# A change to a kernel

A Trainium2 kernel in raw Bass. Each change is traced through the code before it is run; then its result is given, and at the end why.

## The inputs

The reference program's inputs, by name, type and shape:

~~~text
x: float32 [625, 768]
src: int32 [10000]
dst: int32 [10000]
edge_type_8: int32 [10000]
L0_gnn_W1: float32 [8, 768, 768]
L0_gnn_root1: float32 [768, 768]
L0_gnn_b1: float32 [768]
L0_gnn_W2: float32 [8, 768, 768]
L0_gnn_root2: float32 [768, 768]
L0_gnn_b2: float32 [768]
L0_ffn_posembed: float32 [16, 768]
L0_ffn_pos_w: float32 [768, 768]
L0_ffn_pos_b: float32 [768]
L0_ffn_gate_w: float32 [768, 768]
L0_ffn_gate_b: float32 [768]
L0_ffn_eg_w: float32 [16, 384, 768]
L0_ffn_eu_w: float32 [16, 384, 768]
L0_ffn_ed_w: float32 [16, 768, 768]
L0_ffn_sg_w: float32 [768, 1536]
L0_ffn_su_w: float32 [768, 1536]
L0_ffn_sd_w: float32 [1536, 768]
L0_ffn_ln_g: float32 [768]
L0_ffn_ln_b: float32 [768]
L0_ffn_m1_w: float32 [768, 768]
L0_ffn_m1_b: float32 [768]
L0_ffn_m2_w: float32 [768, 768]
L0_ffn_m2_b: float32 [768]
~~~

## The kernel

This version passes the check below. Parts that the changes do not touch are left out, as marked.

~~~python
import math
from contextlib import ExitStack
import concourse.bass as bass
import concourse.mybir as mybir
F32 = mybir.dt.float32
BF16 = mybir.dt.bfloat16
I32 = mybir.dt.int32
U32 = mybir.dt.uint32
ALU = mybir.AluOpType
ACT = mybir.ActivationFunctionType
AX_X = mybir.AxisListType.X
TOK, D = 625, 768
NREL, NEDGE = 8, 10000
NEXP, KTOP = 16, 384
SI = 2 * D
TP = 125
NT = TOK // TP
P = 128
KD = D // P
KK = KTOP // P
# ... lines 21 to 26 left out
HALF = D // 2
# ... lines 28 to 31 left out
TOK_HALVES = [(0, 313), (313, 312)]
# ... lines 33 to 88 left out
class Turn:
    def __init__(self, units, streams, first, earlier=None, times=1):
# ... lines 91 to 97 left out
        kinds = {"units": [True] * self.n, "minima": [s != FLIP for s in stages],
                 "moves": [s not in (0, FLIP) for s in stages], "sums": self.shared}
        self.below = {kind: [sum(flags[0:u]) for u in range(self.n + 1)] for kind, flags in kinds.items()}
        self.base = {kind: 0 if earlier is None else earlier.base[kind] + times * earlier.below[kind][earlier.n]
# ... lines 102 to 142 left out
def shares(view, turn, u):
    dim = next(d for d in range(1, len(view.shape)) if view.shape[d] > 1)
    eighths = 3 if u >= turn.streams else 2 if u in turn.joint else 6 if turn is REGULAR and u in turn.free else 4
# ... lines 146 to 183 left out
def build(nc, x, src, dst, etype, gnn, ffn, out):
    y_dram = nc.dram_tensor("messages_dram", (TOK * NREL, D), F32, kind="Internal").ap()
    cinv_dram = nc.dram_tensor("inverse_count_dram", (TOK * NREL, 1), F32, kind="Internal").ap()
    x1_dram = nc.dram_tensor("residual_dram", (TOK, D), F32, kind="Internal").ap()
# ... lines 188 to 191 left out
    with ExitStack() as whole:
# ... lines 193 to 200 left out
        h_tok = keep("h_tok", [TP, NT, D])
        h_feat = keep("h_feat", [P, KD, TOK])
        xs = keep("xs", [P, 2, KD, TP])
        feat = keep("feat", [TP, NT * D])
        gate_w = keep("gate_w", [P, KD, D])
        gate_b = keep("gate_b", [1, D])
        gate_loaded = whole.enter_context(nc.semaphore("gate_loaded"))
        m1_loaded = whole.enter_context(nc.semaphore("m1_loaded"))
        graph(nc, x, src, dst, etype, gnn, ffn, tiles, chunks, y_dram, cinv_dram, x1_dram, ident, neg_ident, ones, zeros,
              pe_t, pe_now, h_tok, h_feat, xs, feat, gate_w, gate_b, gate_loaded)
        y_tok = keep("y_tok", [TP, NT, D])
        experts(nc, ffn, chunks, ident, neg_ident, ones, zeros, pe_t, pe_now, h_tok, h_feat, xs, feat, y_tok, gate_w,
# ... lines 213 to 219 left out
def normalise(dve, link, rows, result, stats, mean_var, rstd, eps, std_asked, std_ready):
    for t in range(NT):
        for half in range(2):
            dve.bn_stats(stats[:, t, half, :], rows[:, t, half * HALF:(half + 1) * HALF])
# ... lines 224 to 243 left out
def settle(engine, waits_over):
    engine.sem_inc(waits_over, 1)
# ... lines 246 to 249 left out
def take_tile(act, h_feat, slot, t):
    return act.copy(h_feat[:, :, t * TP:(t + 1) * TP].rearrange("p (a b) c -> p a b c", a=2),
                    slot[:, :, 0:3 * TP].rearrange("p a (b c) -> p a b c", c=TP))
def normalise_tile(dve, link, row, result, stats, mean_var, rstd, eps, asked, answered):
    for half in range(2):
        last = dve.bn_stats(stats[:, half, :], row[:, half * HALF:(half + 1) * HALF])
# ... lines 256 to 265 left out
def graph(nc, x, src, dst, etype, gnn, ffn, tiles, chunks, y_dram, cinv_dram, x1_dram, ident, neg_ident, ones, zeros, pe_t,
          pe_now, h_tok, h_feat, xs, feat, gate_w, gate_b, gate_loaded):
    with ExitStack() as ctx:
        def sb(name, shape, dt=F32):
            return ctx.enter_context(nc.sbuf_tensor(f"{name}_g", shape, dt))
        def sem(name):
            return ctx.enter_context(nc.semaphore(f"{name}_g"))
# ... lines 273 to 277 left out
        x_tok = sb("x_tok", [TP, NT, D])
# ... lines 279 to 286 left out
        w_rel = [sb(f"w_rel_{j}", [P, KD, D]) for j in range(2)]
        root_w = sb("root_w", [P, KD, D])
        root_b = sb("root_b", [1, D])
# ... lines 290 to 307 left out
        rows = sb("rows", [EC, 2 * NT, D])
# ... lines 309 to 315 left out
        pos_e, pos_b, counts = feat[0:NEXP, 0:D], feat[0:1, D:2 * D], feat[0:NREL, 2 * D:2 * D + TOK]
        pe_rows = feat[0:NEXP, 3 * D:4 * D].rearrange("p (a b) -> p a b", a=2)
# ... lines 318 to 322 left out
        ps_pos = slots[0][:, 0, HALF:HALF + KD * NEXP].rearrange("p (k e) -> p k e", e=NEXP)
        ps_logit = slots[1][0:NEXP, :, 0:HALF]
# ... lines 325 to 354 left out
        def spans_of(engine):
            before = 0
            for t in range(NT):
                first = engine.value_load(spans[0:1, 0, t:t + 1], min_val=0, max_val=NCP - NB)
                count = engine.value_load(spans[0:1, 1, t:t + 1], min_val=1, max_val=NCP // NB)
                yield t, first, count, before
                before = before + count
# ... lines 362 to 365 left out
        def _(sync):
# ... lines 367 to 381 left out
            def store_and_load(layer, turn):
                w_by_rel = gnn[layer][0].rearrange("r (k p) n -> r p k n", p=P)
                for j in range(2):
                    sync.wait_ge(act_took[layer], turn * NT + (4 if j == 0 else 6))
                    settle(sync, stores_sent)
                    sync.wait_ge(dve_took[layer], turn * NT + (3 if j == 0 else 6))
                    settle(sync, stores_sent)
# ... lines 389 to 403 left out
            for layer in range(len(gnn)):
# ... lines 405 to 413 left out
                for n in range(2 * NT):
                    j, t = n // NT, n % NT
                    sync.wait_ge((act_took, dve_took)[n % 2][layer], LAST * NT + (n // 2 + 2))
                    settle(sync, stores_sent)
# ... lines 418 to 432 left out
        def _(pool):
            def scale(t):
# ... lines 435 to 437 left out
                pool.tensor_tensor(xs[:, t % 2, :, :], h_feat[:, :, t * TP:(t + 1) * TP],
# ... lines 439 to 459 left out
            with pool.Fori(0, NC // GU) as turn:
                pool.tensor_copy(seg_now[:, :], seg_idx[:, bass.ds(turn * GU, GU)]).then_inc(pool_link, 1)
                pool.wait_ge(pool_link, turn * 2 + 3)
                settle(pool, settled)
# ... lines 464 to 472 left out
            for layer in range(len(gnn)):
                for j in range(2):
                    pool.wait_ge(y_stored[layer][j], 16 * (LAST + 1))
                    settle(pool, settled)
                pool.wait_ge(last_stored[layer], 16 * 2 * NT)
                settle(pool, settled)
# ... lines 479 to 481 left out
                for t, _, count, before in spans_of(pool):
                    with pool.Fori(0, count) as turn:
                        for j in range(NB):
                            pool.wait_ge(idx_copied[layer], (before + turn) * NB + (j + 1))
                            settle(pool, idx_seen)
# ... lines 487 to 497 left out
        def _(pe):
# ... lines 499 to 504 left out
            def message(layer, turn, j, t, count_chunks=None):
# ... lines 506 to 511 left out
                for half in range(2):
                    cols = slice(half * HALF, (half + 1) * HALF)
                    for k in range(KD):
                        last = pe.matmul(slots[2 + n % 2][0:TP, half, 0:HALF], h_feat[:, k, t * TP:(t + 1) * TP],
# ... lines 516 to 518 left out
                    if count_chunks is not None and n < COUNTING:
# ... lines 520 to 527 left out
            def root(layer, t):
                for half in range(2):
                    cols = slice(half * HALF, (half + 1) * HALF)
                    for k in range(KD):
                        pe.matmul(slots[t % 4][0:TP, half, 0:HALF], h_feat[:, k, t * TP:(t + 1) * TP],
                                  root_w[:, k, cols], start=(k == 0), stop=False)
            def gate(t, slot):
                pe.wait_ge(xs_made, t + 1)
                for half in range(2):
                    cols = slice(half * HALF, (half + 1) * HALF)
                    pe.matmul(slot[0:TP, half, 0:HALF], ones[0:1, 0:TP], gate_b[0:1, cols], start=True, stop=False)
                    for k in range(KD):
                        last = pe.matmul(slot[0:TP, half, 0:HALF], xs[:, t % 2, k, :], gate_w[:, k, cols],
# ... lines 541 to 547 left out
            def pos_logits():
                pe.wait_ge(pos_copied, 1)
                for half in range(2):
                    cols = slice(half * HALF, (half + 1) * HALF)
# ... lines 552 to 581 left out
            for layer in range(len(gnn)):
# ... lines 583 to 608 left out
                for t, _, count, before in spans_of(pe):
                    slot = slots[t % 4]
                    with pe.Fori(0, count) as turn:
                        for j in range(NB):
                            pe.wait_ge(row_got[layer][j], (before + turn) * 16 + 16)
                            pe.wait_ge(hot_ready[layer], (before + turn) * NB + (j + 1))
                            for half in range(2):
                                last = pe.matmul(slot[0:TP, half, 0:HALF], hot[:, j, :],
                                                 rows[:, j, half * HALF:(half + 1) * HALF], start=False, stop=False)
                            last.then_inc(chunk_done[layer], 1)
                    for half in range(2):
                        last = pe.matmul(slot[0:TP, half, 0:HALF], ones[0:1, 0:TP],
                                         root_b[0:1, half * HALF:(half + 1) * HALF], start=False, stop=True)
# ... lines 622 to 648 left out
        def take(engine, copy, layer, turn, n):
# ... lines 650 to 652 left out
            copy(y_out[j][:, t, :].rearrange("p (a b) -> p a b", a=2),
                 slots[2 + n % 2][0:TP, :, 0:HALF]).then_inc((act_took, dve_took)[n % 2][layer], 1)
        @block.scalar
        def _(act):
            def take_features(n, t):
                act.wait_ge(turned[n], t + 1)
                take_tile(act, h_feat, slots[t % 4], t).then_inc(feat_taken[n], 1)
# ... lines 660 to 662 left out
            def take_gate(t, slot):
                for half in range(2):
                    act.wait_ge(gated, 2 * t + half + 1)
                    act.copy(gate_columns(feat, t, half),
                             slot[0:TP, half, 0:HALF].rearrange("p (b x) -> p b x", b=BLK)).then_inc(gate_taken, 1)
# ... lines 668 to 672 left out
            for layer in range(len(gnn)):
# ... lines 674 to 677 left out
                if layer == 0:
                    for t in range(NT):
# ... lines 680 to 684 left out
                        act.activation(h_tok[:, t, :].rearrange("p (a b) -> p a b", a=2), slots[t % 4][0:TP, :, 0:HALF],
# ... lines 686 to 702 left out
        def _(dve):
# ... lines 704 to 755 left out
            def residual(t):
                dve.wait_ge(summed[1], t + 1)
                row = x_tok[:, t, :].rearrange("p (a b) -> p a b", a=2)
                link(dve.tensor_tensor(row, slots[t % 4][0:TP, :, 0:HALF], row, ALU.add))
# ... lines 760 to 770 left out
            for layer in range(len(gnn)):
# ... lines 772 to 789 left out
                for t, first, count, before in spans_of(dve):
                    with dve.Fori(0, count) as turn:
                        for j in range(NB):
                            dve.wait_ge(chunk_done[layer], (before + turn) * NB + (j + 1))
# ... lines 794 to 816 left out
def experts(nc, ffn, chunks, ident, neg_ident, ones, zeros, pe_t, pe_now, h_tok, h_feat, xs, feat, y_tok, gate_w, gate_b,
            m1_loaded):
    with ExitStack() as ctx:
        def sb(name, shape, dt=F32):
            return ctx.enter_context(nc.sbuf_tensor(name, shape, dt))
        def sem(name):
            return ctx.enter_context(nc.semaphore(name))
        TURNS = [(t, 0, KK) for t in range(NT - 1)] + [(NT - 1, 0, KK - 1), (NT - 1, KK - 1, KK)]
        NTURN, NGU, NHALF = len(TURNS), KD * len(TOK_HALVES), 2 * NT
        SP = SI // KTOP
        SPF = SP // 2
        SGU = KK * len(TOK_HALVES)
        PIECE = 2 * SGU + NHALF
        PIECES = 2 * NHALF
        NSET, NKEPT = 3, 2
        AHEAD = NT - 1
        NIN, NEARLY, NLATE = NTURN + 2 * NGU, 2 * AHEAD, NHALF - 2 * AHEAD
        PER_TURN = NIN + 2 * NHALF
# ... lines 835 to 837 left out
        LOOP_BASE = SECOND_IN + NIN + NLATE
        LAST_BASE = LOOP_BASE + (NEXP - 3) * PER_TURN
        LAST_IN = LAST_BASE + NHALF + PIECE
        CLOSE_BASE = LAST_IN + NIN + NHALF
        END_BASE = CLOSE_BASE + PIECE
        assert PER_TURN % 2 == SECOND_BASE % 2 == SECOND_IN % 2 == LOOP_BASE % 2 == LAST_IN % 2 == END_BASE % 2 == 0
        assert (SPF, SP) == (2, 4)
        PAUSED = 3 * KK * HALF
        EXPS = SORTED + 2
        INVERT = EXPS + NT + 3
        SCALE = INVERT + 1
        BEGIN = SCALE + NT - 1
        def is_set(e, t):
            return t < AHEAD and not (isinstance(e, int) and e == 0)
        def before(e, of_expert, of_piece):
            done = SPF if not isinstance(e, int) or e < NEXP - 2 else SPF + 1 if e == NEXP - 2 else SP
            return e * of_expert + done * of_piece
        def before_piece(q, of_expert, of_piece):
            return (0 if q < SPF else NEXP - 2 if q == SPF else NEXP - 1) * of_expert + q * of_piece
# ... lines 857 to 862 stand in the diff
        pay_side = sb("pay_side", [TP, 2 * NT * KTOP // 2])
        pay_top = sb("pay_top", [TP, NT * JOINED])
        h_mixed = h_tok[:, :, :].rearrange("p t d -> p (t d)")
        h_places = h_mixed.rearrange("p (i b t) -> p i b t", b=BLK, t=NT)
        neg_max = sb("neg_max", [TP, NT])
        exp_sum = sb("exp_sum", [TP, NT])
        table = sb("table", [TP, 1])
        mlp_in = sb("mlp_in", [TP, NT, KTOP])
        u_feat = sb("u_feat", [P, KK, TOK])
        up_act = sb("up_act", [P, 2, TOK_HALVES[0][1]])
        hid = sb("hid", [P, KD, TOK])
        y_part = u_feat[:, :, :].rearrange("p k c -> p (k c)")[0:TP, 0:D].rearrange("p (h x) -> p h x", h=2)
        third_rest = u_feat[:, :, :].rearrange("p k c -> p (k c)")[0:TP, D:D + RUN * NT // 2]
        third = mlp_in[:, :, :].rearrange("p t x -> p (t x)")
        third_key = third[:, 0:RUN * NT].rearrange("p (i t) -> p i t", t=NT)
        third_pays = [part.rearrange("p (i t) -> p i t", t=NT)
                      for part in (third[:, RUN * NT:RUN * NT + RUN * NT // 2], third_rest[:, :])]
        mask_ps = ctx.enter_context(nc.psum_tensor("mask_ps", [P, NMASK * MASK], F32))
        slot_ps = ctx.enter_context(nc.psum_tensor("slot_ps", [P, 2 * BANK], F32))
        slots = [slot_ps[:, j * BANK:(j + 1) * BANK] for j in range(2)]
        last_keys = key_top[:, :].rearrange("p (j t) -> p j t", t=NT)
        last_pays = pay_top[:, :].rearrange("p (j t) -> p j t", t=NT)
        gu_loaded, down_loaded, loads_sent = sem("gu_loaded"), sem("down_loaded"), sem("loads_sent")
        filled, emptied = sem("filled"), sem("emptied")
        xs_ready, pe_now_ready, feat_ready = sem("xs_ready"), sem("pe_now_ready"), sem("feat_ready")
        hid_ready, y_added = sem("hid_ready"), sem("y_added")
        primed, seeded, maxed, minned, mask_made = (sem("primed"), sem("seeded"), sem("maxed"), sem("minned"),
                                                    sem("mask_made"))
        bias_set, bias_ready, slots_primed = sem("bias_set"), sem("bias_ready"), sem("slots_primed")
        kept_keys, kept_pays = sem("kept_keys"), sem("kept_pays")
        pay_copied, moved, pays_done, pay_set = sem("pay_copied"), sem("moved"), sem("pays_done"), sem("pay_set")
        pays_added, pays_taken = sem("pays_added"), sem("pays_taken")
        sort_waits, pool_waits = sem("sort_waits"), sem("pool_waits")
        max_ready, exp_ready, inv_ready = sem("max_ready"), sem("exp_ready"), sem("inv_ready")
        weighted, u_ready = sem("weighted"), sem("u_ready")
        block = ctx.enter_context(nc.Block())
        def in_banks(view):
            if len(view.shape) != 3 or view.shape[1] % 2 or columns(view) <= BANK:
                return view
            return view.rearrange("p (two r) x -> p two r x", two=2)
        def part_in_banks(view, turn, u):
            s, part, parts = turn.units[u]
            if s == APART:
                quarters = view.rearrange("p n (two x) -> p n two x", two=2)
                half = quarters.shape[3] // 2
                return quarters[:, :, :, part * half:part * half + half]
            view = part_of(view, part, parts)
            return view if s < JOIN else in_banks(view)
        def fewer(view, turn, u):
            part = turn.units[u][1]
            rows = view[:, part * 128:min(part * 128 + 128, JOINED - RUN), :]
            return rows.rearrange("p (two r) x -> p two r x", r=64)
        def compared(turn, u):
            s, part, parts = turn.units[u]
            first, second = pair((feat if s == 0 else key)[:, :], key_top[:, :], STAGES[s])
            if s == FLIP:
                second = third_key[:, ::-1, :]
# ... lines 920 to 995 left out
        gate_parts = [[4 * HALF, 3 * HALF]] * NHALF
        def mixed_parts(nk, nf):
            return [[KK * TOK_HALVES[0][1]] * (nk // KK)] * (2 * nf * len(TOK_HALVES))
        def down_parts(nf):
            return [[KK * HALF] * (nf // KK)] * NHALF
# ... lines 1001 to 1007 left out
        asked_late += [asked(n % 2 == 1, parts) for n, parts in enumerate(mixed_parts(KK, KD))]
# ... lines 1009 to 1014 left out
        REGULAR.free = {u for u in range(REGULAR.n) if u not in weigh_at
                        and all(work is nothing for work, _ in asking.get(u, []))}
        @block.sync
        def _(sync):
            by_exp = {n: ffn[n].rearrange("e (k p) n -> e p k n", p=P) for n in ("eg_w", "eu_w", "ed_w")}
            by_piece = {n: ffn[n].rearrange("(k p) (q n) -> q p k n", p=P, n=KTOP) for n in ("sg_w", "su_w")}
            by_piece["sd_w"] = ffn["sd_w"].rearrange("(q k p) n -> q p k n", p=P, k=KK)
            def load(to, dram, n, loaded):
                sync.dma_start(to, dram[bass.ds(n, 1)].rearrange("a p k n -> p (a k) n")).then_inc(loaded, 16)
            def load_piece(q, gu_free, down_free):
                if gu_free is not None:
                    sync.wait_ge(filled, gu_free)
                    settle(sync, loads_sent)
                load(w_exp[:, :, 0:KTOP], by_piece["sg_w"], q, gu_loaded)
                load(w_exp[:, :, KTOP:2 * KTOP], by_piece["su_w"], q, gu_loaded)
                if down_free is not None:
                    sync.wait_ge(filled, down_free)
                    settle(sync, loads_sent)
                load(w_piece_down[:, :, :], by_piece["sd_w"], q, down_loaded)
            def load_expert(e, gu_free, down_free):
                sync.wait_ge(filled, gu_free)
                settle(sync, loads_sent)
                load(w_exp[:, 0:KK, :], by_exp["eg_w"], e, gu_loaded)
                load(w_exp[:, KK:2 * KK, :], by_exp["eu_w"], e, gu_loaded)
                sync.wait_ge(filled, down_free)
                settle(sync, loads_sent)
                load(w_exp[:, :, :], by_exp["ed_w"], e, down_loaded)
            load_piece(0, None, None)
            load_piece(1, OPEN_BASE + 2 * SGU, SECOND_BASE)
            load_expert(0, SECOND_BASE + NEARLY + 2 * SGU, SECOND_IN + NIN)
            with sync.Fori(1, NEXP - 2) as e:
                base = LOOP_BASE + (e - 1) * PER_TURN + NHALF
                load_expert(e, base, base + (NEARLY + NIN))
            sync.wait_ge(feat_ready, NEXP * NHALF)
            settle(sync, loads_sent)
            sync.dma_start(gate_w[:, :, :], chunks(ffn["m1_w"])).then_inc(m1_loaded, 16)
# ... lines 1051 to 1057 stand in the diff
                pe.wait_ge(emptied, n - 1)
            def turn_tile(n, bank, e, t, first, last_k, part):
                pe.wait_ge(u_ready, e * NT + (t + 1))
                room(n)
                for k in range(first, last_k):
                    last = pe.transpose(slots[bank][:, (k - first) * TP:(k - first + 1) * TP],
                                        mlp_in[:, t, k * P:(k + 1) * P], ident[0:TP, 0:TP])
                last.then_inc(filled, 1)
            def mixed(n, bank, ins, nk, weight, first, count, inputs, loads, part):
                if part == 0:
                    if inputs is not None:
                        pe.wait_ge(emptied, inputs)
                    if loads is not None:
                        pe.wait_ge(gu_loaded, loads * 32)
                    room(n)
                for k in range(part * KK, part * KK + KK):
                    last = pe.matmul(slots[bank][:, 0:count], weight(bank, k), ins[:, k, first:first + count],
                                     start=(k == 0), stop=(k == nk - 1))
                if part == nk // KK - 1:
                    last.then_inc(filled, 1)
            def gate(n, bank, e, t, half, part):
                cols = slice(half * HALF, (half + 1) * HALF)
                slot = slots[bank][0:TP, 0:HALF]
                if part == 0:
                    pe.wait_ge(xs_ready, e * NT + (t + 1))
                    room(n)
                    if is_set(e, t):
                        pe.wait_ge(bias_set, (e - 1) * NEARLY + (2 * t + half + 1))
                    else:
                        pe.matmul(slot, ones[0:1, 0:TP], gate_b[0:1, cols], start=True, stop=False)
                for k in range(part * KK, part * KK + KK):
                    last = pe.matmul(slot, xs[:, t % 2, k, :], gate_w[:, k, cols], start=False, stop=(k == KD - 1),
                                     skip_group_check=is_set(e, t))
                if part == 1:
                    last.then_inc(filled, 1)
            def down(n, bank, t, half, nf, down_w, loads, hids, part):
                if part == 0:
                    if hids is not None:
                        pe.wait_ge(hid_ready, hids + 1)
                        pe.wait_ge(down_loaded, loads * 16)
# ... lines 1098 to 1104 stand in the diff
                return [(gate, (base + n, n % 2, e, t, half), parts) for n, (t, half, parts) in
                        enumerate(halves_of(gate_parts, tiles))]
            def hiddens(base, inputs, ins, nk, nf, weight, loads):
                places = [(f, first, count, side) for f in range(nf) for first, count in TOK_HALVES for side in range(2)]
                return [(mixed, (base + n, side, ins, nk, weight(f), first, count, inputs if n == 0 else None,
                                 loads if n == 0 else None), parts)
                        for n, ((f, first, count, side), parts) in enumerate(zip(places, mixed_parts(nk, nf)))]
            def downs(base, nf, down_w, loads, hids):
                return [(down, (base + n, n % 2, t, half, nf, down_w, loads, hids if n == 0 else None), parts)
                        for n, (t, half, parts) in enumerate(halves_of(down_parts(nf)))]
            def expert_in(e, base):
                turns = [(turn_tile, (base + n, n % 2, e, *place), parts)
                         for n, (place, parts) in enumerate(zip(TURNS, turn_parts))]
                return turns + hiddens(base + NTURN, base + NTURN, u_feat, KK, KD,
# ... lines 1119 to 1131 stand in the diff
            def now(products):
                for work, args, parts in products:
                    for part in range(len(parts)):
                        work(*args, part)
            def sort(turn, i, todo):
                for u in range(turn.n):
                    if results(turn, u)[1] is None:
                        pe.wait_ge(maxed, turn.done("units", i, u + 1))
                    else:
                        pe.wait_ge(minned, turn.done("minima", i, u + 1))
                    for operand, mask in mask_pieces(turn, u):
                        last = pe.matmul(mask, neg_ident[0:TP, 0:TP], operand, start=False, stop=True, skip_group_check=True)
                    last.then_inc(mask_made, 1)
                    do(todo.get(u, []))
            pe.sem_inc(filled, PIECES)
            for first in range(0, NMASK * MASK, BANK):
                last = pe.matmul(mask_ps[0:TP, first:first + BANK], zeros[0:1, 0:TP], zeros[0:1, :], start=True, stop=True)
            last.then_inc(primed, 1)
            for half in range(2):
                pe.matmul(slots[half], zeros[0:1, 0:P], zeros[0:1, :], start=True, stop=True)
                last = pe.matmul(slots[half][0:TP, 0:HALF], ones[0:1, 0:TP], gate_b[0:1, half * HALF:(half + 1) * HALF],
                                 start=True, stop=True)
            last.then_inc(slots_primed, 1)
            sort(OPENING, 0, beside(OPENING, gate_products(1, PIECES) + piece(0, OPEN_BASE), 0, 1, OPENING.n - 6))
            sort(REGULAR, 1, beside_all(
                REGULAR, gate_products(2, SECOND_BASE, range(AHEAD)) + piece(1, SECOND_BASE + NEARLY),
                expert_in(0, SECOND_IN) + gate_products(2, SECOND_IN + NIN, range(AHEAD, NT)), 0))
            with pe.Fori(2, NEXP - 1) as i:
                base = LOOP_BASE + (i - 2) * PER_TURN
                sort(REGULAR, i, beside_all(
                    REGULAR, expert_out(i - 2, base) + gate_products(i + 1, base + NHALF, range(AHEAD)),
                    expert_in(i - 1, base + (NHALF + NEARLY))
                    + gate_products(i + 1, base + (NHALF + NEARLY + NIN), range(AHEAD, NT)), 0))
            sort(REGULAR, NEXP - 1, beside_all(
                REGULAR, expert_out(NEXP - 3, LAST_BASE) + 2 * [PAUSE] + piece(2, LAST_BASE + NHALF),
                [PAUSE] + expert_in(NEXP - 2, LAST_IN) + [PAUSE] + expert_out(NEXP - 2, LAST_IN + NIN), 0))
# ... lines 1168 to 1174 stand in the diff
                if not (isinstance(e, int) and e == 0):
                    pool.wait_ge(xs_ready, e * NT)
                pool.tensor_copy(pe_now[:, :], pe_t[:, :, bass.ds(e, 1)].rearrange("p k a -> p (k a)")).then_inc(pe_now_ready, 1)
                pool.wait_ge(pe_now_ready, e + 1)
            def scale(e, t):
                if not (isinstance(e, int) and e == 0 and t < 2):
                    pool.wait_ge(feat_ready, e * NHALF + 2 * max(t - 1, 0))
                pool.tensor_tensor(xs[:, t % 2, :, :], h_feat[:, :, t * TP:(t + 1) * TP],
                                   pe_now[:, :].rearrange("p (k a) -> p k a", a=1).to_broadcast([P, KD, TP]),
                                   ALU.mult).then_inc(xs_ready, 1)
            def hidden(base, n, f, first, count):
                pool.wait_ge(emptied, base + (2 * n + 2))
                pool.tensor_tensor(hid[:, f, first:first + count], hid[:, f, first:first + count],
                                   up_act[:, n % 2, 0:count], ALU.mult).then_inc(hid_ready, 1)
            def add_to_y(n, t, half):
                cols = slice(half * HALF, (half + 1) * HALF)
                pool.wait_ge(emptied, n + 1)
                pool.tensor_tensor(y_tok[:, t, cols], y_tok[:, t, cols], y_part[:, half, :], ALU.add).then_inc(y_added, 1)
            def gate_products(e, tiles=range(NT)):
                return [(scale, (e, t + 2), parts) if half == 1 and t + 2 < NT else (nothing, (), parts)
                        for t, half, parts in halves_of(gate_parts, tiles)]
            def hiddens(base, nk, nf):
                places = [(f, first, count, side) for f in range(nf) for first, count in TOK_HALVES for side in range(2)]
                return [(hidden, (base, n // 2, f, first, count), parts) if side == 1 else (nothing, (), parts)
                        for n, ((f, first, count, side), parts) in enumerate(zip(places, mixed_parts(nk, nf)))]
            def downs(base, nf):
                return [(add_to_y, (base + n, t, half), parts) for n, (t, half, parts) in enumerate(halves_of(down_parts(nf)))]
            def expert_in(base):
                return [(nothing, (), parts) for parts in turn_parts] + hiddens(base + NTURN, KK, KD)
            def expert_out(base):
                return downs(base, KD)
            def piece(base):
                return hiddens(base, KD, KK) + [PAUSE] + downs(base + 2 * SGU, KK)
            def now(products):
                for work, args, _ in products:
                    work(*args)
            def add_pays(turn, i, u):
                pool.wait_ge(pays_done, turn.done("units", i, turn.needs[u]))
                pool.wait_ge(pays_taken, turn.done("sums", i, turn.needs[u]))
# ... lines 1214 to 1216 left out
            def take_pays(turn, i, u):
                first, second = [shares(side, turn, u)[1].bitcast(I32) for side in payloads(turn, u)[0:2]]
                pool.wait_ge(moved, turn.done("moves", i, u + 1))
                pool.wait_ge(pays_added, turn.done("sums", i, u + 1))
                pool.tensor_tensor(second, shares(pay_was(turn, u), turn, u)[1].bitcast(I32), first,
                                   ALU.subtract).then_inc(pays_taken, 1)
            def keep_pays(turn, i, u):
                pool.wait_ge(pays_done, turn.done("units", i, u))
                pool.wait_ge(pays_taken, turn.done("sums", i, u))
                settle(pool, pool_waits)
# ... lines 1227 to 1233 left out
            def features_sorted(turn, i, u):
                pool.wait_ge(pays_done, turn.done("units", i, u))
                pool.wait_ge(pays_taken, turn.done("sums", i, u))
            def sort(turn, i, todo):
                for u in range(turn.n):
# ... lines 1239 to 1246 left out
                    if turn is REGULAR and u in weigh_at:
# ... lines 1248 to 1259 left out
                    scale(e, t)
            pool.memset(y_tok[:, :, :], 0.0).then_inc(y_added, 1)
            pool.wait_ge(y_added, 1)
            pool.sem_inc(hid_ready, 1)
            pool.sem_inc(pe_now_ready, 1)
            pool.sem_inc(xs_ready, NT)
            begin_gate(1)
            sort(OPENING, 0, beside(OPENING, gate_products(1) + piece(OPEN_BASE), 2, 1, OPENING.n - 6))
            begin_gate(2)
            sort(REGULAR, 1, beside_all(REGULAR, gate_products(2, range(AHEAD)) + piece(SECOND_BASE + NEARLY),
                                        expert_in(SECOND_IN) + gate_products(2, range(AHEAD, NT)), 2))
            with pool.Fori(2, NEXP - 1) as i:
                base = LOOP_BASE + (i - 2) * PER_TURN
                begin_gate(i + 1)
                sort(REGULAR, i, beside_all(
                    REGULAR, expert_out(base) + gate_products(i + 1, range(AHEAD)),
                    expert_in(base + (NHALF + NEARLY)) + gate_products(i + 1, range(AHEAD, NT)), 2))
            sort(REGULAR, NEXP - 1, beside_all(REGULAR, expert_out(LAST_BASE) + 2 * [PAUSE]
# ... lines 1278 to 1286 stand in the diff
        def _(act):
            def turned(n, bank, ys, t, first, last):
                if t == 0:
                    act.wait_ge(y_added, ys + 1)
                act.wait_ge(filled, n + 1)
                act.copy(u_feat[:, first:last, t * TP:(t + 1) * TP],
                         slots[bank][:, 0:(last - first) * TP].rearrange("p (k c) -> p k c", c=TP)).then_inc(emptied, 1)
            def mixed(n, bank, pair_n, hids, f, first, count):
                act.wait_ge(filled, n + 1)
                if bank == 0:
                    act.wait_ge(hid_ready, hids + max(pair_n, 1))
                    act.activation(hid[:, f, first:first + count], slots[0][:, 0:count], ACT.Silu).then_inc(emptied, 1)
                else:
                    act.copy(up_act[:, pair_n % 2, 0:count], slots[1][:, 0:count]).then_inc(emptied, 1)
            def set_bias(n, bank, half):
                act.wait_ge(emptied, n - 1)
                act.copy(slots[bank][0:TP, 0:HALF], bias_rows[:, half * HALF:(half + 1) * HALF]).then_inc(bias_set, 1)
            def with_biases(products):
                if products[0][0] is take_feat:
# ... lines 1306 to 1308 left out
                for n, (work, args, parts) in enumerate(products):
                    later = products[n + 2] if n + 2 < len(products) else None
                    if later is not None and later[0] is take_feat and is_set(*later[1][2:4]):
# ... lines 1312 to 1317 left out
            def take_feat(n, bank, e, t, half):
                act.wait_ge(filled, n + 1)
# ... lines 1320 to 1324 left out
                act.copy(gate_columns(feat, t, half),
                         slots[bank][0:TP, 0:HALF].rearrange("p (b x) -> p b x", b=BLK)).then_inc(feat_ready, 1)
                act.wait_ge(feat_ready, e * NHALF + (2 * t + half + 1))
                act.sem_inc(emptied, 1)
            def summed(n, bank, ys, t, half):
                act.wait_ge(filled, n + 1)
                act.wait_ge(y_added, ys + max(2 * t + half, 1))
                act.copy(y_part[:, half, :], slots[bank][0:TP, 0:HALF]).then_inc(emptied, 1)
# ... lines 1333 to 1335 left out
            def hiddens(base, nk, nf, hids):
                places = [(f, first, count) for f in range(nf) for first, count in TOK_HALVES for _ in range(2)]
                return [(mixed, (base + n, n % 2, n // 2, hids, *place), parts)
                        for n, (place, parts) in enumerate(zip(places, mixed_parts(nk, nf)))]
            def downs(base, nf, ys):
                return [(summed, (base + n, n % 2, ys, t, half), parts)
                        for n, (t, half, parts) in enumerate(halves_of(down_parts(nf)))]
            def expert_in(e, base):
                turns = [(turned, (base + n, n % 2, before(e, NHALF, NHALF), *place), parts)
                         for n, (place, parts) in enumerate(zip(TURNS, turn_parts))]
                return turns + hiddens(base + NTURN, KK, KD, before(e, NGU, SGU))
            def expert_out(e, base):
                return downs(base, KD, before(e, NHALF, NHALF))
            def piece_in(q, base):
                return hiddens(base, KD, KK, before_piece(q, NGU, SGU))
            def piece_out(q, base):
                return downs(base + 2 * SGU, KK, before_piece(q, NHALF, NHALF))
            def piece(q, base):
                return piece_in(q, base) + [PAUSE] + piece_out(q, base)
            def now(products):
                for work, args, _ in products:
                    work(*args)
# ... lines 1358 to 1364 left out
            def seed(turn, i, u):
# ... lines 1366 to 1371 left out
                if u >= NMASK or turn is not OPENING:
                    act.wait_ge(pays_done, turn.done("units", i, 0) + (u - NMASK + 1))
                act.copy(seed_of(turn, u), compared(turn, u)[0]).then_inc(seeded, 1)
            def copy_pays(turn, i, u):
# ... lines 1376 to 1379 left out
                act.wait_ge(pays_taken, turn.done("sums", i, turn.needs[u]))
# ... lines 1381 to 1397 left out
            def sort(turn, i, todo, following=None):
                for u in range(turn.n):
                    if u + 1 < turn.n:
                        seed(turn, i, u + 1)
                    if turn is not CLOSING and u == 0:
                        if turn is REGULAR:
                            act.wait_ge(kept_pays, i * NKEPT)
                        preset(0)
                        if turn is REGULAR:
                            act.wait_ge(pays_done, turn.done("units", i, 0))
                        preset(1)
                    if turn is not CLOSING and u == 1:
# ... lines 1410 to 1414 left out
                    if turn is REGULAR and u == exps_at[0] - 1:
                        act.activation(table[:, :], ident[0:TP, 0:1], ACT.Exp)
                    if turn is REGULAR and u in exps_at:
# ... lines 1418 to 1420 left out
                    if turn is REGULAR and SCALE <= u < SCALE + NT:
# ... lines 1422 to 1428 left out
            act.wait_ge(slots_primed, 1)
            for half in range(2):
                act.copy(bias_rows[:, half * HALF:(half + 1) * HALF], slots[half][0:TP, 0:HALF]).then_inc(bias_ready, 1)
            act.wait_ge(bias_ready, 2)
            act.sem_inc(emptied, PIECES)
            sort(OPENING, 0, beside(OPENING, with_biases(gate_products(1, PIECES) + piece(0, OPEN_BASE)), 1, 1,
                                    OPENING.n - 6), REGULAR)
            sort(REGULAR, 1, beside_all(
                REGULAR, with_biases(gate_products(2, SECOND_BASE, range(AHEAD)) + piece(1, SECOND_BASE + NEARLY)),
                with_biases(expert_in(0, SECOND_IN) + gate_products(2, SECOND_IN + NIN, range(AHEAD, NT))), 1), REGULAR)
            with act.Fori(2, NEXP - 1) as i:
                base = LOOP_BASE + (i - 2) * PER_TURN
                sort(REGULAR, i, beside_all(
                    REGULAR, with_biases(expert_out(i - 2, base) + gate_products(i + 1, base + NHALF, range(AHEAD))),
                    with_biases(expert_in(i - 1, base + (NHALF + NEARLY))
                                + gate_products(i + 1, base + (NHALF + NEARLY + NIN), range(AHEAD, NT))), 1), REGULAR)
            sort(REGULAR, NEXP - 1, beside_all(
                REGULAR, expert_out(NEXP - 3, LAST_BASE) + 2 * [PAUSE] + piece(2, LAST_BASE + NHALF),
# ... lines 1447 to 1458 stand in the diff
        def _(dve):
            def larger_keys(turn, i, u):
                s, part, _ = turn.units[u]
                dve.wait_ge(seeded, turn.done("units", i, u + 1))
                if s == JOIN:
                    if turn is not OPENING:
                        dve.wait_ge(mask_made, turn.done("units", i, SORTED + 1))
                elif s > 0:
                    dve.wait_ge(mask_made, turn.done("units", i, turn.needs[u]))
                elif turn is not OPENING:
                    dve.wait_ge(maxed, turn.done("units", i, 0))
                    dve.wait_ge(minned, turn.done("minima", i, 0))
                if s == FLIP or (s == 0 and turn is not OPENING):
                    dve.wait_ge(kept_keys, i)
                dve.tensor_tensor(results(turn, u)[0], seed_of(turn, u), compared(turn, u)[1],
                                  ALU.max).then_inc(maxed, 1)
            def smaller_keys(turn, i, u):
                smaller, seed, second = results(turn, u)[1], seed_of(turn, u), compared(turn, u)[1]
                if smaller is None:
# ... lines 1478 to 1482 left out
            def first_pays(turn, i, u):
# ... lines 1484 to 1486 left out
                if s == 0:
                    dve.wait_ge(pay_set, i * NSET + (part + 2))
                    settle(dve, sort_waits)
                    row_b = part_of(pair(h_mixed, None, STAGES[0])[1], part, parts)
                    dve.copy_predicated(first, mask_of(turn, u), row_b)
                elif s == FLIP:
                    dve.wait_ge(pays_done, turn.done("units", i, turn.needs[u]))
                    dve.wait_ge(pays_taken, turn.done("sums", i, turn.needs[u]))
                    dve.wait_ge(kept_pays, i * NKEPT)
                    settle(dve, sort_waits)
                    dve.copy_predicated(larger, mask_of(turn, u), second).then_inc(pays_done, 1)
                else:
                    dve.wait_ge(pay_copied, turn.done("moves", i, u + 1))
                    if turn.shared[u]:
                        dve.wait_ge(pays_added, turn.done("sums", i, u + 1))
                    settle(dve, sort_waits)
                    dve.copy_predicated(larger, mask_of(turn, u), second).then_inc(moved, 1)
            def second_pays(turn, i, u):
# ... lines 1505 to 1510 left out
                elif s != FLIP:
# ... lines 1512 to 1517 left out
                    settle(dve, sort_waits)
# ... lines 1519 to 1525 left out
            def sort(turn, i, following):
                for u in range(1, turn.streams):
                    if turn is REGULAR and u == INVERT:
# ... lines 1529 to 1535 left out
                    if turn is REGULAR and u == SORTED + 1:
# ... lines 1537 to 1569 left out
def output(nc, ffn, tiles, chunks, ident, ones, x1_dram, y_tok, m1, m1_loaded, out):
    with ExitStack() as ctx:
        def sb(name, shape, dt=F32):
            return ctx.enter_context(nc.sbuf_tensor(f"{name}_o", shape, dt))
        def sem(name):
            return ctx.enter_context(nc.semaphore(f"{name}_o"))
        m2 = sb("m2", [P, KD, D])
# ... lines 1577 to 1579 left out
        m2_b = sb("m2_b", [1, D])
        x1 = sb("x1", [TP, NT, D])
        yn = sb("yn", [TP, NT, D])
# ... lines 1583 to 1607 left out
        def _(dve):
# ... lines 1609 to 1615 left out
            for t in range(NT):
                dve.wait_ge(second_done, t + 1)
                dve.tensor_tensor(yn[:, t, :].rearrange("p (a b) -> p a b", a=2), slots[t % 2][0:TP, :, 0:HALF],
# ... lines 1619 to 1633 left out
        def _(pe):
# ... lines 1635 to 1651 left out
            for t in range(NT):
                if t >= 2:
                    pe.wait_ge(added, t - 1)
                for half in range(2):
                    cols = slice(half * HALF, (half + 1) * HALF)
                    pe.matmul(slots[t % 2][0:TP, half, 0:HALF], ones[0:1, 0:TP], m2_b[0:1, cols], start=True, stop=False)
                    for f in range(KD):
                        last = pe.matmul(slots[t % 2][0:TP, half, 0:HALF], hid[:, f, t * TP:(t + 1) * TP], m2[:, f, cols],
                                         start=False, stop=(f == KD - 1))
                last.then_inc(second_done, 1)
FFN_NAMES = ["posembed", "pos_w", "pos_b", "gate_w", "gate_b", "eg_w", "eu_w", "ed_w", "sg_w", "su_w", "sd_w",
             "ln_g", "ln_b", "m1_w", "m1_b", "m2_w", "m2_b"]
def kernel(**inputs):
# ... lines 1665 to 1671 left out
    out = nc.dram_tensor("out", (TOK, D), F32, kind="ExternalOutput").ap()
# ... lines 1673 to 1676 left out
~~~

## The check

Each version is built for the chip and then run in the instruction-level simulator with its race detector on. The run must end, and the outputs must be finite and agree with the reference within bounds. A version can fail by a data race, a semaphore race, a deadlock, NaN or inf, wrong values, a read of memory that it has not written, or a refusal by the build. The simulator fills memory that was never written with NaN and refuses most reads of bytes that still belong to an earlier tile.

## Change 1, to the kernel above

~~~diff
--- before.py
+++ after.py
@@ -857,6 +857,8 @@
         bias_rows = sb("bias_rows", [TP, D])
         w_exp = sb("w_exp", [P, KD, D])
         w_piece_down = sb("w_piece_down", [P, KK, D])
+        NFIRST = KD - 2
+        first_rows = h_feat[:, :, :].rearrange("p k c -> p (k c)")[:, 0:NFIRST * D].rearrange("p (k n) -> p k n", n=D)
         key = sb("key", [TP, NT * D])
         key_top = sb("key_top", [TP, NT * JOINED])
         pay = sb("pay", [TP, NT * D])
@@ -1051,7 +1053,15 @@
             load_piece(2, LAST_BASE + NHALF, LAST_BASE + NHALF)
             load_expert(NEXP - 2, LAST_BASE + NHALF + 2 * SGU, LAST_IN + NIN)
             load_piece(3, CLOSE_BASE, CLOSE_BASE)
-            load_expert(NEXP - 1, CLOSE_BASE + 2 * SGU, END_BASE + NIN)
+            sync.wait_ge(filled, CLOSE_BASE + 2 * SGU)
+            settle(sync, loads_sent)
+            load(w_exp[:, 0:KK, :], by_exp["eg_w"], NEXP - 1, gu_loaded)
+            load(w_exp[:, KK:2 * KK, :], by_exp["eu_w"], NEXP - 1, gu_loaded)
+            sync.dma_start(first_rows, by_exp["ed_w"][NEXP - 1, :, 0:NFIRST, :]).then_inc(down_loaded, 16)
+            sync.wait_ge(filled, END_BASE)
+            settle(sync, loads_sent)
+            sync.dma_start(w_piece_down[:, 0:KD - NFIRST, :], by_exp["ed_w"][NEXP - 1, :, NFIRST:KD, :]).then_inc(
+                down_loaded, 16)
         @block.tensor
         def _(pe):
             def room(n):
@@ -1098,7 +1108,7 @@
                     room(n)
                 for f in range(part * KK, part * KK + KK):
                     last = pe.matmul(slots[bank][0:TP, 0:HALF], hid[:, f, t * TP:(t + 1) * TP],
-                                     down_w[:, f, half * HALF:(half + 1) * HALF], start=(f == 0), stop=(f == nf - 1))
+                                     down_w(f)[:, half * HALF:(half + 1) * HALF], start=(f == 0), stop=(f == nf - 1))
                 if part == nf // KK - 1:
                     last.then_inc(filled, 1)
             def gate_products(e, base, tiles=range(NT)):
@@ -1119,13 +1129,16 @@
                                        lambda f: lambda bank, k: w_exp[:, bank * KK + k, f * P:(f + 1) * P],
                                        before(e, 1, 1) + 1)
             def expert_out(e, base):
-                return downs(base, KD, w_exp, before(e, 1, 1) + 1, before(e, NGU, SGU) + NGU)
+                return downs(base, KD, lambda f: w_exp[:, f, :], before(e, 1, 1) + 1, before(e, NGU, SGU) + NGU)
+            def last_out(e, base):
+                return downs(base, KD, lambda f: first_rows[:, f, :] if f < NFIRST else w_piece_down[:, f - NFIRST, :],
+                             before(e, 1, 1) + 2, before(e, NGU, SGU) + NGU)
             def piece_in(q, base):
                 return hiddens(base, None, h_feat, KD, KK,
                                lambda f: lambda bank, k: w_exp[:, k, bank * KTOP + f * P:bank * KTOP + (f + 1) * P],
                                before_piece(q, 1, 1) + 1)
             def piece_out(q, base):
-                return downs(base + 2 * SGU, KK, w_piece_down, before_piece(q, 1, 1) + 1,
+                return downs(base + 2 * SGU, KK, lambda f: w_piece_down[:, f, :], before_piece(q, 1, 1) + 1,
                              before_piece(q, NGU, SGU) + SGU)
             def piece(q, base):
                 return piece_in(q, base) + [PAUSE] + piece_out(q, base)
@@ -1168,7 +1181,7 @@
             sort(CLOSING, NEXP, beside(CLOSING, piece_in(3, CLOSE_BASE), 0, 1, CLOSING.n - 3))
             now(piece_out(3, CLOSE_BASE))
             now(expert_in(NEXP - 1, END_BASE))
-            now(expert_out(NEXP - 1, END_BASE + NIN))
+            now(last_out(NEXP - 1, END_BASE + NIN))
         @block.gpsimd
         def _(pool):
             def set_pe(e):
@@ -1278,9 +1291,11 @@
                                                + piece(LAST_BASE + NHALF), [PAUSE] + expert_in(LAST_IN) + [PAUSE] + expert_out(LAST_IN + NIN), 2))
             sort(CLOSING, NEXP, beside(CLOSING, hiddens(CLOSE_BASE, KD, KK), 2, 1, CLOSING.n - 3))
             features_sorted(CLOSING, NEXP, CLOSING.n)
+            adds = downs(CLOSE_BASE + 2 * SGU, KK)
             for t in range(NT):
                 weigh(NEXP - 1, t)
-            now(downs(CLOSE_BASE + 2 * SGU, KK))
+                now(adds[t:t + 1])
+            now(adds[NT:])
             now(expert_in(END_BASE))
             now(expert_out(END_BASE + NIN))
         @block.scalar
@@ -1447,12 +1462,14 @@
                 [PAUSE] + expert_in(NEXP - 2, LAST_IN) + [PAUSE] + expert_out(NEXP - 2, LAST_IN + NIN), 1), CLOSING)
             sort(CLOSING, NEXP, beside(CLOSING, piece_in(3, CLOSE_BASE), 1, 1, CLOSING.n - 3))
             keys_sorted(CLOSING, NEXP, NEXP - 1, CLOSING.n)
+            sums = piece_out(3, CLOSE_BASE)
             for t in range(NT):
                 exponentials(NEXP - 1, t)
-            now(piece_out(3, CLOSE_BASE))
+                now(sums[t:t + 1])
             act.wait_ge(inv_ready, NEXP)
             for t in range(NT):
                 scale(NEXP - 1, t)
+                now(sums[NT + t:NT + t + 1])
             now(expert_in(NEXP - 1, END_BASE))
             now(expert_out(NEXP - 1, END_BASE + NIN))
         @block.vector
~~~

### Trace

1. The hunks in order.
 - Buffers: `NFIRST = KD - 2 = 4`; `first_rows` is a view of `h_feat`, flat columns 0 to 4*768 = 3072 of KD*TOK = 3750, shaped [128, 4, 768].
 - Sync: the last `load_expert` is split. Gate and up go to `w_exp` as before; four down chunks go to `first_rows` and two to `w_piece_down[:, 0:2, :]`, each adding 16 to `down_loaded`.
 - PE: `down_w` becomes a function of f; `last_out` is new, with load count `before(e,1,1) + 2`.
 - Pool: the adds of piece 3 are interleaved with `weigh`.
 - Act: the sums of piece 3 are interleaved with `exponentials` and `scale`.

2. Shapes and space. 3072 <= 3750, so the slice is in range, and splitting 3072 with n=768 gives k=4. `h_feat` is a `keep` tensor [P, KD, TOK], so "p k c -> p (k c)" is contiguous. No allocation grows. `by_exp["ed_w"]` is "e k-split" [e, p, k, n]; `[NEXP - 1, :, 0:4, :]` is [128, 4, 768] with a contiguous last dim, matching the destination. The second DMA is [128, 2, 768] into `w_piece_down` [P, KK=3, D]. Both are fp32 to fp32 on the SP queue, without a cast. Each is 512 or 256 runs over 16 engines, far below the 65,535 descriptors of the Trainium skill's DMA page.

3. Constants: KD=6, KK=3, NT=5, SGU=6, NGU=12, NHALF=10, SP=4, PIECE=2*6+10=22, NTURN=6, NIN=30. END_BASE = CLOSE_BASE+22. `filled` starts at PIECES=20, and product n needs `filled` n+1 to be done; `filled >= N` therefore means products before N are complete.

4. Who still reads `h_feat` when `first_rows` is written? The gate condition is `filled >= CLOSE_BASE + 12`. PE's readers of `h_feat` are `piece_in`, whose `ins` is `h_feat`; the last is piece_in(3, CLOSE_BASE), products CLOSE_BASE to CLOSE_BASE+11. All twelve have incremented at +12. After that, `expert_in` uses `u_feat` and downs use `hid`. The other reader is Pool's `scale`, which forms `xs` from `h_feat`. The last `begin_gate`/`gate_products(i + 1)` is for i up to NEXP-2, so expert 15; its scales run inside the Fori.

5. Is Pool's last `scale` ordered before the write? PE's `gate` for tile t waits `xs_ready >= e*NT + t + 1`, and every gate product for expert 15 precedes LAST_BASE. So `filled` past LAST_BASE implies all scales done. Sync has also waited `feat_ready >= NEXP*NHALF` earlier. Any writer of `h_feat` was `take_tile` and kin in `graph`, long finished. `output` receives `y_tok`, `x1_dram`, and not `h_feat`. Other uses of `h_feat` in left-out lines of `experts` are not visible. The printed lines show Pool's calls of `weigh` and the payload source views on `h_mixed`, which comes from `h_tok`, a different tensor. Closed on the printed lines.

6. Partition count: `h_feat` has P=128 partitions, and the DMA writes all of them. Good.

7. Is `gate_w` affected? It was reloaded with m1 under `m1_loaded`; unchanged.

8. `w_piece_down` write: sync waits `filled >= END_BASE` = CLOSE_BASE+22, after piece_out(3), products +12 to +21, the last readers of `w_piece_down`. The first write by load_piece(3) was waited by PE through `down_loaded` in `down`, so WAW is ordered through `filled`. Closed.

9. `w_exp` for expert 15: the gate condition +12 is unchanged. The old `ed_w` load had to wait for `END_BASE + NIN` because it overwrote `w_exp`; the new target removes that need.

10. `down_loaded` counts. Loads before: pieces 0..3 (4) plus experts 0..14 (15) = 19, in an order. `before(15,1,1)` = 15 + 4 = 19. The old wait was (19+1)*16 = 320; now (19+2)*16 = 336, and two DMAs bring 19*16 + 32 = 336. Only the full total meets it. Could the new early DMA satisfy an earlier wait? The first_rows DMA is issued at `filled >= CLOSE_BASE+12`. PE's wait for piece 3 is `before_piece(3,1,1)+1` = 15+3+1 = 19, so 19*16 = 304, in `down` at part 0 of product +12, directly after product +11.

11. Follow that. At this moment load_piece(3)'s down load is the 19th, issued at `filled >= CLOSE_BASE` on the `w_piece_down` DMA. If it is not complete, `down_loaded` can hold 288 plus some share. The new DMA adds 16 to the same semaphore, issued when `filled` = CLOSE_BASE+12, with PE still to wait for 304. Nothing on sync waits for `down_loaded` between. So PE's wait for 304 can be met by a mixture: the 19th and 20th DMAs are both in flight on one semaphore.

12. Is there something that makes the 19th complete before the 20th is issued? The sync waits are `wait_ge(filled, CLOSE_BASE)` and then `filled >= CLOSE_BASE + 12`. `filled` +12 comes from `mixed`, which waits `gu_loaded`, not `down_loaded`. The printed load_piece order is sg_w, su_w on `gu_loaded`, then sd_w on `down_loaded`. PE waiting on `gu_loaded` says nothing about sd_w: the Trainium skill's DMA page states that DMA completion is not FIFO per issuing engine, and that two DMAs in flight on one semaphore can fill each other's count.

13. Does the passing code have such an overlap? There, each next `down_loaded` DMA was issued only behind `down_free`, a `filled` value that includes products of the previous down load: load_expert(15) waited `END_BASE + NIN`, after piece_out(3), whose `down` waited for 304. load_piece(3) waits `filled >= CLOSE_BASE`, after expert_out(14) at LAST_IN+NIN..+NHALF, which waited for 288. Load_expert(14)'s down at LAST_IN+NIN follows piece_out(2). So every earlier pair is ordered through PE's wait; the new first_rows DMA is the only one issued before its predecessor is consumed.

14. And gu_loaded: two loads share 32, always waited for both. The last two downs likewise: 320 and 336, waited only at 336; the second is issued after END_BASE, which follows the 304 wait. Fine.

15. Pool's reorder: add n waits `emptied >= n+1` and act's sums. `summed` waits `y_added >= ys + max(n,1)`, so act sum k needs add k-1. Act: exp(0), sum0, ..., exp4, sum4, then `inv_ready`, scale0, sum5. Pool: weigh(t) presumably needs scale(t), then add t; sum t+1 needs y_added ys + t+1, requiring roughly add t. Act's sum1 waits `y_added >= ys+1`, sum2 `>= ys+2`.

16. `y_added` starts at 1 from the memset; ys = 30*... `before_piece(3,NHALF,NHALF)` = 15*10+3*10 = 180 adds, plus 1 = 181 in hand. sum k needs 180+k, so k-1 adds: sum2 needs 182, i.e. add 0 done. Add 0 follows weigh(15, 0) on Pool. If weigh(0) waits `weighted` from act's scale(15, 0), which is after sum4 and `inv_ready`, a cycle arises: sum2 waits add0, add0 behind weigh 0, weigh 0 behind scale 0, scale 0 behind sum4.

17. `weigh`'s body is left out, so what it waits for is unseen. Names give act `scale(NEXP-1, t)` and `weighted`/`u_ready`; PE's `turn_tile` waits `u_ready`. Pool's `weigh(15, t)` may instead use `exp_ready`, with act's `scale` completing it by the inverse; the act order exponentials-then-scale fits Pool multiplying between them, `exponentials(t)`, sum t matching `weigh(t)`, add t. With exponentials feeding weigh, sum t+2 needs add t, behind weigh t, behind exponentials t: no cycle.

18. Finding: the semaphore fault of step 11 rests on printed lines and holds on any schedule as an unordered increment and wait; the cycle of step 16 rests on unseen lines. The version is forecast to fail by a semaphore race on `down_loaded`: the wait for 304 can be met by the first_rows DMA.

Verdict before the run: it fails with a semaphore race (chance of passing: 8 in 100).

### Result

The version failed with a semaphore race.

~~~text
SemaphoreRace: PE (I-8506) waits for semaphore $200 down_loaded >= 304, which can be met by SP (I-5741) (incremented it to 304) and also by SP (I-5746) (incremented it to 320): on hardware the wait may pass after either.
~~~

## Trying a fix

Steps 10 to 12 found this fault: SP (I-5741) is piece 3's `sd_w` load, SP (I-5746) the `first_rows` load, and PE (I-8506) the wait for 304. The repair must order I-5746 behind `down_loaded` 304; a wait on SP does so and leaves the early load in place.

~~~diff
--- before.py
+++ after.py
@@ -1058,4 +1058,6 @@
             load(w_exp[:, 0:KK, :], by_exp["eg_w"], NEXP - 1, gu_loaded)
             load(w_exp[:, KK:2 * KK, :], by_exp["eu_w"], NEXP - 1, gu_loaded)
+            sync.wait_ge(down_loaded, (NEXP - 1 + SP) * 16)
+            settle(sync, loads_sent)
             sync.dma_start(first_rows, by_exp["ed_w"][NEXP - 1, :, 0:NFIRST, :]).then_inc(down_loaded, 16)
             sync.wait_ge(filled, END_BASE)
~~~

Fifteen experts and four pieces give 19 loads, hence 304; the 320 increment now follows every increment that PE's wait counts. The new wait cannot deadlock, because piece 3's load is already issued and depends on nothing later. The added `settle` raises `loads_sent`, which is likely not waited for by a fixed count. The larger risk is the cycle of step 16, but the names `weighted` and `u_ready` make it likely that `weigh` precedes `scale`. Chance of passing: 85 in 100.

The patched version passed the check.

The run confirms, in the simulator alone, that SP's wait for `down_loaded` 304 cures the race. It gives up the overlap of the `first_rows` load with an unfinished `sd_w` load. "The repair must order I-5746 behind `down_loaded` 304" is too strong: a separate semaphore for the last two down loads, awaited in `last_out`, would serve too. The forecast's likely order of `weigh` and `scale` guessed at left-out lines; the pass shows no such cycle.

## Why change 1 failed

For a wait for at least a count, an increment that it did not count is safe when ordered after that wait, or after the increments that it counted; the `first_rows` load had neither order. In the kernel before the change, the next down load was issued only after `piece_out(3, CLOSE_BASE)`, whose first product had already waited for piece 3's load.

A run on a chip could go wrong. The Trainium skill's DMA page says two DMAs in flight on one semaphore can fill each other's count, with stale reads observed on trn2. Here piece 3's matmuls could read old bytes of `w_piece_down`. That was not run on a chip.

The trace in hindsight. The forecast was right. Step 11 decided it, with step 12 showing that `gu_loaded` gives no order and step 13 showing why earlier pairs were safe.

Step 15 is false: "act sum k needs add k-1". The counter holds 1 + 180 before this piece, and sum k waits for 180 + k, so from sum 2 on it needs k - 1 adds, the last being add k-2. "requiring roughly add t" for sum t+1 should be add t-1. Steps 16 and 17 use the right count.

Step 8 closes too much: in the failing version the wait for 304 can be met by a mixture, so it does not prove that piece 3's load into `w_piece_down` is complete, and `filled` does not order the later write there behind it. In the patched version SP's own wait for 304 stands before both late loads and gives that order. Step 13's last clause is also false: the late load into `w_piece_down` is issued before the `first_rows` load is consumed, which step 14 rightly finds harmless because only the total of 336 is waited for.

Steps 16 and 17 rest on the left-out body of `weigh`. The cycle they raise is settled for the simulator: the patched version leaves the Pool and Act orders alone and passes. So `weigh(NEXP - 1, 0)` does not wait for `scale(NEXP - 1, 0)`, and step 15's presumption that `weigh(t)` needs `scale(t)` is false there.

To carry over. When a change issues a DMA earlier on a semaphore that already counts other loads, check each wait for a smaller count on that semaphore: the new increment must come after that wait, or after the increments that it counts. Loads that are waited for only by their common total need no order among themselves. A wait on a different semaphore gives the order if what raises that semaphore comes after the wait or after those increments, as `filled` past `piece_out(3, CLOSE_BASE)` does and `filled` at `CLOSE_BASE + 2 * SGU` does not.
